# A change to a kernel

A Trainium2 kernel in raw Bass for eight cores. Each change is traced through the code before it is run; then its result is given, and at the end why.

## The inputs

The reference program's inputs, by name, type and shape, before any split over the cores:

~~~text
x: float32 [4, 256, 128]
ctx_1024: float32 [4, 512, 128]
L0_attn_wq: float32 [128, 8, 128]
L0_attn_wk: float32 [128, 8, 128]
L0_attn_wv: float32 [128, 8, 128]
L0_attn_wo: float32 [8, 128, 128]
L0_xattn_cos: float32 [512, 32]
L0_xattn_sin: float32 [512, 32]
L0_xattn_ln_lat_g: float32 [128]
L0_xattn_ln_lat_b: float32 [128]
L0_xattn_ln_ctx_g: float32 [128]
L0_xattn_ln_ctx_b: float32 [128]
L0_xattn_Wq: float32 [128, 1024]
L0_xattn_Wkv: float32 [128, 2048]
L0_xattn_Wo: float32 [1024, 128]
L0_xattn_bo: float32 [128]
L0_ffn_ln1_w: float32 [128]
L0_ffn_ln1_b: float32 [128]
L0_ffn_ln2_w: float32 [128]
L0_ffn_ln2_b: float32 [128]
L0_ffn_Wqkv: float32 [128, 384]
L0_ffn_bqkv: float32 [384]
L0_ffn_Wo: float32 [128, 128]
L0_ffn_bo: float32 [128]
L0_ffn_gate_W: float32 [128, 8]
L0_ffn_fc1_w: float32 [8, 512, 128]
L0_ffn_fc1_b: float32 [8, 512]
L0_ffn_fc2_w: float32 [8, 128, 512]
L0_ffn_fc2_b: float32 [8, 128]
~~~

## The kernel

This version passes the check below. Parts that the changes do not touch are left out, as marked.

~~~python
from collections import namedtuple
from contextlib import ExitStack
import numpy as np
import concourse.bass as bass
from concourse import mybir
F32 = mybir.dt.float32
F32R = mybir.dt.float32r
BF16 = mybir.dt.bfloat16
U32 = mybir.dt.uint32
ALU = mybir.AluOpType
ACT = mybir.ActivationFunctionType
AX = mybir.AxisListType
CORES = 8
P = 128
D = 128
B, S = 4, 256
NT = S // P
SC = 512
CT = SC // P
AH = 8
XH, XD = 16, 64
XQ = XH // 4
XS = 2 * XQ
FH, FD = 16, 8
FG = FH // 4
E, FF = 8, 512
FT = FF // P
EPS = 1e-5
MASKED = -1e30
CLIP_LO, CLIP_HI = float(np.exp(np.float32(-11.0))), float(np.exp(np.float32(11.0)))
C_ID, C_MASK, C_IOTA, C_LOW = 0, P, 3 * P, 3 * P + E
N_CONST = C_LOW + 2
V_CTX, V_LAT, V_LN1, V_LN2, V_BQ, V_BK = 0, 2, 4, 6, 8, 8 + FG
N_VEC = V_BK + FG
W1, W2, WB = 0, FF, 2 * FF
N_EXP = 2 * FF + FT
Norm = namedtuple("Norm", "raw stats eps rstd out stat mv r n")
Norm2 = namedtuple("Norm2", "sum raw stats eps rstd out first stat mv v r")
def wait(eng, sem, n):
    if n > 0:
        eng.wait_ge(sem, n)
def build_program(nc, a, out):
    with ExitStack() as ctx:
        build(nc, ctx, a, out)
def build(nc, ctx, a, out):
    def sb(name, shape, dt=F32):
        return ctx.enter_context(nc.sbuf_tensor(name, shape, dt))
    def sem(name):
        return ctx.enter_context(nc.semaphore(name))
    def sems(text):
        return [sem(n) for n in text.split()]
    PS = ctx.enter_context(nc.psum_tensor("PS", [P, 8, 512], F32))
    def bank(i):
        return PS[:, i, :]
    def mm3(pe, o, w_hi, w_lo, m_hi, m_lo, start=True, stop=True):
        pe.matmul(o, w_hi, m_hi, start=start, stop=False)
        pe.matmul(o, w_hi, m_lo, start=False, stop=False)
        return pe.matmul(o, w_lo, m_hi, start=False, stop=stop)
    def keep_clock(pe, n, o):
        for _ in range(n):
            pe.matmul(o, idle[:, 0:P], idle[:], start=True, stop=True)
    idle = sb("idle", [P, 512], BF16)
    const = sb("const", [P, N_CONST])
    ident = const[:, C_ID:C_ID + P]
    ident16 = sb("ident16", [P, P], BF16)
    mask16 = sb("mask16", [P, 4, P], BF16)
    vec = sb("vec", [P, N_VEC])
    qk_bias = sb("qk_bias", [P, 2, FG])
    low_bias = sb("low_bias", [P, 2, FG])
    euler = sb("euler", [P, 1])
    rows = sb("rows", [P, 3, D])
    half = sb("half", [P, CT])
    warm = sb("warm", [P, CT])
    zero = sb("zero", [P, 1])
    c_mean = sb("c_mean", [P, CT])
    x_tok = sb("x_tok", [P, NT, D])
    resid = sb("resid", [P, NT, D])
    x1 = sb("x1", [P, NT, D])
    x2 = sb("x2", [P, NT, D])
    norm = sb("norm", [P, NT, D])
    ctx_tok = sb("ctx_tok", [P, CT, D])
    xT = sb("xT", [P, S])
    xT_hi, xT_lo = sb("xT_hi", [P, S], F32R), sb("xT_lo", [P, S], F32R)
    cT = sb("cT", [P, SC])
    cT_hi, cT_lo = sb("cT_hi", [P, SC], F32R), sb("cT_lo", [P, SC], F32R)
# ... lines 86 to 105 left out
    xw_hi, xw_lo = sb("xw_hi", [P, 2048], F32R), sb("xw_lo", [P, 2048], F32R)
    xwq = sb("xwq", [P, XH * XD])
    xv = sb("xv", [P, CT, XH, 2, 32])
    qS = sb("qS", [P, 2, 2 * S])
    ones = sb("ones", [P, 32])
    xs = sb("xs", [P, 2, 4, S])
    xs_b = sb("xs_b", [P, 4, S])
    k_term = xs[:, 1].rearrange("p (a i) n -> p a (i n)", a=2)
    xrd = sb("xrd", [P, S])
    OT = v_sb[:].rearrange("p t (u n) -> p (t u) n", n=S)
    x_wo = sb("x_wo", [P, 2 * XQ, D])
    f_wqk = sb("f_wqk", [P, 2 * FG * P])
    f_wv = sb("f_wv", [P, D])
    f_wo = sb("f_wo", [P, FG, D])
    fT = sb("fT", [P, S])
    f_hi, f_st = sb("f_hi", [P, FG, 3 * P], F32R), sb("f_st", [P, FG, 3 * P], F32R)
    fv = xv[:].rearrange("p t h a d -> p (t h a d)")[:, 0:NT * FH * 32]\
        .rearrange("p (t h d) -> p t h d", t=NT, h=FH)
    fs = arena_x[:, 0:2048].rearrange("p (b h n) -> p b h n", b=2, h=4)
    fpT = arena_x[:, 2048:4096].rearrange("p (b j n) -> p b j n", b=2, j=8)
    fmx, fden, frd = (sb(n, [P, 2, 4]) for n in ("fmx", "fden", "frd"))
    foT = sb("foT", [P, 2, P])
    gate_w = sb("gate_w", [P, E])
    fc2_b = sb("fc2_b", [E, D])
    x3 = sb("x3", [P, 1, D])
    res3 = sb("res3", [P, D])
    n3 = sb("n3", [P, 1, D])
    nT = sb("nT", [P, P])
    gl, top, topf, gw, g1, g2, gates = (sb(n, [P, w]) for n, w in (
        ("gl", E), ("top", 8), ("topf", 2), ("gw", 4), ("g1", E), ("g2", E), ("gates", E)))
    topi = sb("topi", [P, 8], U32)
# ... lines 137 to 146 left out
    LATE = 16 * 8
    def norm_of(name, n):
        return Norm(*(sem(f"{name}_{s}") for s in ("raw", "stats", "eps", "rstd", "out")),
                    sb(f"{name}_stat", [P, n, 6]), sb(f"{name}_mv", [P, n, 2]),
                    sb(f"{name}_r", [P, n]), n)
    def norm2_of(name):
        return Norm2(*(sem(f"{name}_{s}") for s in ("sum", "raw", "stats", "eps", "rstd", "out", "first")),
                     sb(f"{name}_stat", [P, NT, 6]), sb(f"{name}_mv", [P, NT, 2]),
                     sb(f"{name}_v", [P, 2, NT]), sb(f"{name}_r", [P, 2, NT]))
    ln_c, ln_3, ln_o = (norm_of(*x) for x in (("lnc", CT), ("ln3", 1), ("lno", 1)))
    ln_1, ln_2 = norm2_of("ln1"), norm2_of("ln2")
    def ln_stats(dve, ln, src):
        for t in range(ln.n):
            dve.bn_stats(ln.stat[:, t, :], src[:, t, :]).then_inc(ln.raw, 1)
        for t in range(ln.n):
            dve.wait_ge(ln.raw, t + 1)
            dve.bn_aggr(ln.mv[:, t, :], ln.stat[:, t, :]).then_inc(ln.stats, 1)
        dve.wait_ge(ln.stats, ln.n)
        dve.tensor_scalar(ln.r[:], ln.mv[:, :, 1], EPS, None, ALU.add).then_inc(ln.eps, 1)
    def ln_rstd(pool, ln):
        pool.wait_ge(ln.eps, 1)
        pool.tensor_tensor(ln.r[:], ln.r[:], half[:, 0:ln.n], ALU.pow).then_inc(ln.rstd, 1)
    def ln_apply(dve, ln, src, dst):
        dve.wait_ge(ln.rstd, 1)
        for t in range(ln.n):
            dve.tensor_scalar(dst[:, t, :], src[:, t, :], ln.mv[:, t, 0:1], ln.r[:, t:t + 1],
                              ALU.subtract, ALU.mult).then_inc(ln.out, 1)
    def ln2_stats(dve, ln, src):
        for t in range(NT):
            dve.wait_ge(ln.sum, t + 1)
            dve.bn_stats(ln.stat[:, t, :], src[:, t, :]).then_inc(ln.raw, 1)
        for t in range(NT):
            dve.wait_ge(ln.raw, t + 1)
            dve.bn_aggr(ln.mv[:, t, :], ln.stat[:, t, :]).then_inc(ln.stats, 1)
        dve.wait_ge(ln.stats, NT)
        dve.tensor_scalar(ln.v[:, 0, :], ln.mv[:, :, 1], 1.0 + EPS, EPS * EPS, ALU.mult, ALU.add).then_inc(ln.eps, 1)
        dve.tensor_scalar(ln.v[:, 1, :], ln.mv[:, :, 1], EPS, None, ALU.add).then_inc(ln.eps, 1)
    def ln2_rstd(pool, ln, i):
        pool.wait_ge(ln.eps, i + 1)
        pool.tensor_tensor(ln.r[:, i, :], ln.v[:, i, :], half[:, 0:NT], ALU.pow).then_inc(ln.rstd, 1)
    def ln2_apply(dve, ln, i, src, dst, tiles, done):
        dve.wait_ge(ln.rstd, i + 1)
        for t in range(tiles):
            dve.tensor_scalar(dst[:, t, :], src[:, t, :], ln.mv[:, t, 0:1], ln.r[:, i, t:t + 1],
                              ALU.subtract, ALU.mult).then_inc(done, 1)
    p_warm, p_mask, p_xT, p_idle, p_half, p_zero = sems("p_warm p_mask p_xT p_idle p_half p_zero")
    a_whi, a_wlo, a_whi2, a_wlo2, a_W, a_wvhi, a_wvlo, a_V, a_vsb = sems(
# ... lines 194 to 200 left out
    x_Q, x_qT, x_S, x_exp, x_clip, x_s2, x_O, x_D, x_rd, x_on, x_Y = sems(
        "x_Q x_qT x_S x_exp x_clip x_s2 x_O x_D x_rd x_on x_Y")
    f_wq, f_qb, f_lb, f_T, f_act, f_QK, f_V, f_hid, f_std, f_zero, f_vsb, m2_x2b = sems(
        "f_wq f_qb f_lb f_T f_act f_QK f_V f_hid f_std f_zero f_vsb m2_x2b")
    g_S, g_max, g_exp, g_rd, g_prob, g_PT, g_pTa, g_pTv, g_O, g_oT, g_Y = sems(
        "g_S g_max g_exp g_rd g_prob g_PT g_pTa g_pTv g_O g_oT g_Y")
# ... lines 207 to 209 left out
    KV = [("key", 0, 0), ("key", 0, 1), ("key", 1, 0), ("key", 1, 1), ("value", 0, 0), ("value", 0, 1),
          ("value", 0, 2), ("key", 2, 0), ("value", 0, 3), ("key", 2, 1), ("value", 1, 0), ("value", 1, 1),
          ("key", 3, 0), ("value", 1, 2), ("key", 3, 1), ("value", 1, 3)]
    KV_BANK = [2] * 7 + [7, 0, 1, 2, 0, 7, 0, 2, 0]
    KV_MID = {8: 6, 9: 8}
    KV_END = {2: 0, 3: 1, 4: 2, 5: 3, 6: 4, 7: 5, 8: 7, 9: 9, 10: 10}
    KV_NORM, KV_LATE = range(11, 15), range(15, 16)
    KV_DVE = [j for j, (kind, n, _) in enumerate(KV) if kind == "key" and n >= 2]
    KV_ACT = [j for j in range(len(KV)) if j not in KV_DVE]
    XK, XV = 0, 1024
    XW_CHUNKS = [XK, XK + 512, XV, XV + 512]
    POOL_ROPE = {4: ((0, 0), (0, 1)), 5: ((0, 2),), 6: ((0, 3), (0, 4)), 7: ((0, 5), (1, 0)), 8: ((1, 1),),
                 9: ((1, 2), (1, 3)), 10: ((1, 4), (1, 5))}
    POOL_XW = {1: 0, 3: 1, 5: 2, 8: 3}
    def out_bank(n):
        return (7, 2)[n % 2]
    def query_place(n, part):
        return (1 - part, 0) if n == 0 else (1, part * S)
    def kv_columns(j):
        kind, n, part = KV[j]
        return slice(XK + 256 * n + P * part, XK + 256 * n + P * part + P) if kind == "key" else \
            slice(XV + 512 * n, XV + 512 * n + 512)
    IDLE_START, IDLE_LN2, IDLE_T, IDLE_S, IDLE_LN3 = 10, 10, 3, 6, 8
    COPY_ACT = (0, 1)
    QK_BANK = (0, 1, 2, 7)
    AW_PARTS = [(0, 256), (256, 512), (512, 1024), (1024, 1536), (1536, 2048)]
    def aw_step(k):
        return {1: 3, 3: 4}.get(k)
    def xw_step(k):
        return {1: 0, 3: 1, 4: 2, 6: 3}.get(k)
    with nc.Block() as block:
        @block.sync
        def _(sp):
            sp.dma_start(xT[:], a["xT"]).then_inc(in_xT, 16)
            def aw_part(c):
                sp.dma_start(aw[:, c * 512:(c + 1) * 512], a["a_w"][c]).then_inc(in_aw[c], 16)
            def xw_part(c):
                cs = slice(c * 512, c * 512 + 512)
                sp.dma_start(xw[:, cs], a["x_w"][:, cs]).then_inc(in_xw[c], 16)
            def wvo_part(g):
                sp.dma_start(awvo[:, g], a["a_wvo"][g]).then_inc(in_wvo[g], 16)
# ... lines 251 to 267 left out
            sp.dma_start(x_wo[:], a["x_wo"]).then_inc(in_late, 16)
            sp.dma_start(f_wqk[:], a["f_wqk"]).then_inc(in_late, 16)
            sp.dma_start(f_wv[:], a["f_wv"]).then_inc(in_late, 16)
            sp.dma_start(f_wo[:], a["f_wo"]).then_inc(in_late, 16)
# ... lines 272 to 280 left out
        def _(pe):
            QK, CB, SB, PT, YB, WV = 0, 2, 3, 5, 6, 7
            def drained(j):
                if j in KV_DVE:
                    pe.wait_ge(x_kprod, KV_DVE.index(j) + 1)
                else:
                    pe.wait_ge(x_kvout, KV_ACT.index(j) + 1)
            def kv_tile(j):
# ... lines 289 to 300 left out
                if KV[j][0] == "key":
                    mm3(pe, bank(KV_BANK[j]), xw_hi[:, ws], xw_lo[:, ws], cT_hi[:], cT_lo[:]).then_inc(x_kv, 1)
                else:
                    t = slice(KV[j][2] * P, KV[j][2] * P + P)
                    mm3(pe, bank(KV_BANK[j]), cT_hi[:, t], cT_lo[:, t], xw_hi[:, ws], xw_lo[:, ws]).then_inc(x_kv, 1)
            def value_output_weights(g):
                pe.wait_ge(in_wvo[g], 16)
                wait(pe, a_vsb, 2 * g)
                for j in range(4):
                    last = pe.matmul(PS[:, WV, j * P:(j + 1) * P], awvo[:, g, 0, j, :], awvo[:, g, 1, j, :],
                                     start=True, stop=True)
                last.then_inc(a_W, 1)
            pe.wait_ge(p_idle, 1)
            keep_clock(pe, IDLE_START, bank(YB))
            for k in range(AH + 4):
                for u in ((0, 1) if k == 0 else (k + 1,)):
                    if u < AH:
                        pe.wait_ge(p_xT, 2)
                        pe.wait_ge(*((a_wlo, min(u + 1, 3)) if u < 4 else (a_wlo2, u // 2 - 1)))
                        wait(pe, a_rot, u - 1)
                        for j in range(2):
# ... lines 322 to 345 left out
                if k in (2, 3, 6, 7):
# ... lines 347 to 349 left out
                    ts = slice(t * P, (t + 1) * P)
                    mm3(pe, bank(WV), xT_hi[:, ts], xT_lo[:, ts], wvo_hi[:], wvo_lo[:]).then_inc(a_V, 1)
                if k in KV_MID:
                    kv_tile(KV_MID[k])
                u = k - 1
                if 0 <= u < AH:
# ... lines 356 to 362 left out
                    pe.matmul(s[:, S:3 * P], q[:, P:S], kk[:, P:S], start=False, stop=True,
                              skip_group_check=True).then_inc(a_S, 1)
                if k == 1:
                    pe.wait_ge(ln_c.out, CT)
# ... lines 367 to 372 left out
            YB, QB, SB = 0, 1, 3
# ... lines 374 to 380 left out
            def queries(n):
                pe.wait_ge(l_act, 1)
                pe.wait_ge(in_late, LATE)
                wait(pe, x_qT, 2 * n)
                wait(pe, x_rd, n - 1)
                for part in range(2):
                    w = (2 * n + part) * P
                    b, c = query_place(n, part)
                    if (n, part) == (0, 1):
                        drained(13)
                    pe.matmul(PS[:, b, c:c + S], xwq[:, w:w + P], lT[:],
                              start=True, stop=True, skip_group_check=True).then_inc(x_Q, 1)
            def scores(s):
                n, j = s // 2, s % 2
# ... lines 395 to 442 left out
            def outputs(n):
                pe.wait_ge(x_kvout, len(KV_ACT))
                for part in range(2):
                    u = 2 * n + part
                    pe.wait_ge(x_on, u + 1)
                    for t in range(NT):
                        last = pe.matmul(PS[:, YB, t * D:(t + 1) * D], OT[:, u, t * P:(t + 1) * P], x_wo[:, u, :],
                                         start=(u == 0 and t == 0), stop=(u == 2 * XQ - 1), skip_group_check=True)
                last.then_inc(x_Y, 1)
            queries(0)
# ... lines 453 to 465 left out
                if s % 2 == 0 and 0 < s < XS:
                    denominators(s // 2 - 1)
                if s % 2 == 1 and s >= 3:
                    outputs((s - 3) // 2)
            outputs(XQ - 1)
            TB, VB, SB, PT, OB, YB = 7, 2, 3, 0, 2, 7
            keep_clock(pe, IDLE_LN2, bank(TB))
            for t in range(NT):
                pe.wait_ge(ln_2.out, t + 1)
                last = pe.transpose(PS[:, TB, t * P:(t + 1) * P], norm[:, t, :], ident)
            last.then_inc(f_T, 1)
            keep_clock(pe, IDLE_T, bank(QK_BANK[0]))
            def group(g):
                pe.wait_ge(f_act, 1)
                pe.wait_ge(f_wq, 1)
                pe.matmul(PS[:, QK_BANK[g], 0:P], f_wqk[:, g * P:(g + 1) * P], fT[:, 0:P], start=True, stop=True)
                pe.matmul(PS[:, QK_BANK[g], P:3 * P], f_wqk[:, (FG + g) * P:(FG + g + 1) * P], fT[:],
                          start=True, stop=True).then_inc(f_QK, 1)
            def group_scores(g, p):
                pe.wait_ge(f_std, g + 1)
                wait(pe, g_exp, 4 * (g - 1) + 2 * p + 2)
                for hh in (2 * p, 2 * p + 1):
                    pe.matmul(PS[:, SB + hh, 0:S], ident16[:], mask16[:, 0:2, :], start=True, stop=False,
                              skip_group_check=True)
                for hh in (2 * p, 2 * p + 1):
                    r = slice(32 * hh, 32 * hh + 32)
                    last = pe.matmul(PS[:, SB + hh, 0:S], f_st[r, g, 0:P], f_st[r, g, P:3 * P],
                                     start=False, stop=True, skip_group_check=True)
                last.then_inc(g_S, 1)
            def group_probs(g, p):
                wait(pe, (g_pTa, g_pTv)[p], g)
                pe.wait_ge(f_std, p + 1)
                pe.wait_ge(g_prob, 2 * g + p + 1)
                for j in range(4):
                    last = pe.transpose(PS[:, PT + p, j * P:(j + 1) * P],
                                        fs[:, g % 2, 2 * p + j // 2, (j % 2) * P:(j % 2 + 1) * P], ident)
                last.then_inc(g_PT, 1)
            for g in range(FG):
                group(g)
            def group_outputs(g):
                pe.wait_ge(f_vsb, 1)
                pe.wait_ge(f_std, FG)
                wait(pe, g_oT, g)
                for hh in range(4):
                    pe.wait_ge((g_pTa, g_pTv)[hh // 2], g + 1)
                    for t in range(NT):
                        last = pe.matmul(PS[32 * hh:32 * hh + 32, OB, 0:P], fv[:, t, 4 * g + hh, :],
                                         fpT[:, g % 2, 2 * hh + t, :], start=(t == 0), stop=(t == NT - 1),
                                         skip_group_check=True)
                last.then_inc(g_O, 1)
            for k in range(FG + 3):
                for p in range(2):
                    if k < FG and (k < 2 or p == 1):
                        group_scores(k, p)
                    if k == FG and p == 1:
                        group_outputs(FG - 2)
                    if 0 <= k - 1 < FG:
                        group_probs(k - 1, p)
                if k == 0:
                    keep_clock(pe, IDLE_S, bank(PT))
                if 2 <= k + 1 < FG:
                    group_scores(k + 1, 0)
                if k == 1:
                    pe.wait_ge(f_std, 3)
                    for t in range(NT):
                        last = pe.matmul(PS[:, VB, t * D:(t + 1) * D], fT[:, t * P:(t + 1) * P], f_wv[:],
                                         start=True, stop=True)
                    last.then_inc(f_V, 1)
                g = k - 3
                if 0 <= g < FG:
                    pe.wait_ge(g_oT, g + 1)
                    pe.matmul(PS[:, YB, 0:D], foT[:, g % 2, :], f_wo[:, g, :], start=(g == 0),
                              stop=(g == FG - 1)).then_inc(g_Y, 1)
                g = k - 2
                if 0 <= g < FG and k != FG:
                    group_outputs(g)
            HB, EB, GB, TB, BB = 0, (2, 3, 7), 4, 5, 6
            keep_clock(pe, IDLE_LN3, bank(TB))
            pe.wait_ge(ln_3.out, 1)
            pe.transpose(PS[:, TB, 0:P], n3[:, 0, :], ident).then_inc(d_T, 1)
            keep_clock(pe, IDLE_T, bank(HB))
            pe.wait_ge(d_nT, 1)
            pe.wait_ge(in_ex, 16 * E)
            for k in range(E + 1):
                if k < E:
                    wait(pe, e_gelu, FT * (k - 1))
                    for f in range(FT):
                        last = pe.matmul(PS[:, HB + k % 2, f * P:(f + 1) * P],
                                         experts[:, k, W1 + f * P:W1 + (f + 1) * P], nT[:], start=True, stop=True)
                    last.then_inc(e_H, 1)
                if k == 0:
                    pe.matmul(PS[:, GB, 0:E], nT[:], gate_w[:], start=True, stop=True).then_inc(d_G, 1)
                if k == 2:
                    pe.wait_ge(d_g, 3)
# ... lines 560 to 570 left out
                if k == 2:
                    pe.wait_ge(d_gTs, 1)
                    pe.matmul(PS[:, BB, 0:D], gT[:], fc2_b[:], start=True, stop=True).then_inc(d_B, 1)
        @block.scalar
        def _(act):
            act.wait_ge(p_half, 1)
            act.activation(warm[:], half[:], ACT.Exp).then_inc(p_warm, 1)
            act.dma_start(const[:], a["const"]).then_inc(in_const, 16)
            act.dma_start(vec[:], a["vec"]).then_inc(in_vec, 16)
            def split_aw(c):
                cs = slice(*AW_PARTS[c])
                act.wait_ge(in_aw[max(c - 1, 0)], 16)
                act.copy(aw_hi[:, cs], aw[:, cs]).then_inc(a_whi2, 1)
# ... lines 584 to 589 left out
            def kv_out(j):
                kind, n, st = KV[j]
                if j in KV_DVE:
                    return
                act.wait_ge(x_kv, j + 1)
                if kind == "key":
                    act.copy(kT[:, n, st, :], bank(KV_BANK[j])).then_inc(x_kvout, 1)
                else:
                    act.copy(xv[:, st, 8 * n:8 * n + 8, :, :],
                             bank(KV_BANK[j]).rearrange("p (h a d) -> p h a d", h=8, a=2)).then_inc(x_kvout, 1)
            CB, SB, PT, WV = 2, 3, 5, 7
            def high_wvo(g):
                act.wait_ge(a_W, g + 1)
                act.copy(wvo_hi[:], bank(WV)).then_inc(a_wvhi, 1)
            split_aw(2)
            act.wait_ge(c_neg, 1)
# ... lines 606 to 608 left out
            for k in range(AH + 3):
# ... lines 610 to 618 left out
                if 0 <= u < AH:
                    act.wait_ge(a_PT, u + 1)
                    wait(act, a_PV, u - 1)
                    act.copy(pT[:, u % 2, :], PS[:, PT, 0:3 * P]).then_inc(a_pT, 1)
                if aw_step(k) is not None:
                    split_aw(aw_step(k))
                if k == 4:
                    high_wvo(1)
                if k in (2, 3, 6, 7):
                    g, t = k // 4, k % 2
                    act.wait_ge(a_V, 2 * g + t + 1)
                    act.copy(v_sb[:, t, g * 512:(g + 1) * 512], bank(WV)).then_inc(a_vsb, 1)
                if k == 0:
                    act.wait_ge(ln_c.rstd, 1)
                    act.wait_ge(p_zero, 1)
                    for t in range(CT):
                        act.wait_ge(c_sub, t + 1)
                        act.activation(ctx_tok[:, t, :], ctx_tok[:, t, :], ACT.Identity, bias=zero[:],
                                       scale=ln_c.r[:, t:t + 1]).then_inc(ln_c.out, 1)
                if k == 1:
                    act.wait_ge(c_T, 1)
                    act.wait_ge(in_vec, 16)
                    act.activation(cT[:], bank(CB), ACT.Identity, bias=vec[:, V_CTX + 1:V_CTX + 2],
                                   scale=vec[:, V_CTX:V_CTX + 1]).then_inc(c_act, 1)
                    act.wait_ge(c_act, 1)
                    act.copy(cT_hi[:], cT[:]).then_inc(c_hi, 1)
# ... lines 645 to 653 left out
            QB, SB = 1, 3
            for j in KV_NORM:
                kv_out(j)
            def queries_copy(n, parts):
                act.wait_ge(x_Q, 2 * n + parts.stop)
                wait(act, x_S, 2 * n - 2)
                w = (parts.stop - parts.start) * S
                b, c = query_place(n, parts.start)
                act.copy(qS[:, n % 2, parts.start * S:parts.stop * S], PS[:, b, c:c + w])\
                    .then_inc(x_qT, parts.stop - parts.start)
            act.wait_ge(l_T, 1)
            act.activation(lT[:], PS[:, QB, 0:S], ACT.Identity, bias=vec[:, V_LAT + 1:V_LAT + 2],
                           scale=vec[:, V_LAT:V_LAT + 1]).then_inc(l_act, 1)
            queries_copy(0, slice(0, 1))
            queries_copy(0, slice(1, 2))
            for s in range(XS):
                for m in range(2):
# ... lines 671 to 673 left out
                        act.wait_ge(x_s2, 2 * (s - 2) + m + 1)
                    act.activation(xp[:, s % 2, 2 * m:2 * m + 2, :, :].rearrange("p i c n -> p (i c n)"),
                                   PS[:, SB + 2 * m:SB + 2 * m + 2, :].rearrange("p a n -> p (a n)"),
                                   ACT.Exp, scale=XD ** -0.5).then_inc(x_exp, 1)
                if s == 0:
                    for j in KV_LATE:
                        kv_out(j)
                    queries_copy(1, slice(0, 2))
                if s % 2 == 1 and 1 < s // 2 + 1 < XQ:
                    queries_copy(s // 2 + 1, slice(0, 2))
            TB, SB, PT, OB = 7, 3, 0, 2
            act.wait_ge(f_T, 1)
            act.activation(fT[:], PS[:, TB, 0:S], ACT.Identity, bias=vec[:, V_LN1 + 1:V_LN1 + 2],
                           scale=vec[:, V_LN1:V_LN1 + 1]).then_inc(f_act, 1)
            def high(g):
                act.wait_ge(f_lb, 2)
                act.wait_ge(f_QK, g + 1)
                for j, cols in enumerate((slice(0, P), slice(P, 3 * P))):
                    act.activation(f_hi[:, g, cols], PS[:, QK_BANK[g], cols], ACT.Identity,
                                   bias=low_bias[:, j, g:g + 1], scale=const[:, C_LOW + j:C_LOW + j + 1])\
                       .then_inc(f_hid, 1)
            for g in range(FG - 1):
                high(g)
            for k in range(FG + 2):
                for p in range(2):
                    if k < FG:
                        for hh in (2 * p, 2 * p + 1):
                            act.wait_ge(g_max, 2 * k + p + 1)
                            wait(act, g_PT, 2 * (k - 1))
                            act.activation(fs[:, k % 2, hh, :], PS[:, SB + hh, 0:S], ACT.Exp,
                                           bias=fmx[:, k % 2, hh:hh + 1], accum_out=fden[:, k % 2, hh:hh + 1])\
                               .then_inc(g_exp, 1)
                    g = k - 1
                    if p == 0 and 0 <= g < FG:
                        act.wait_ge(g_PT, 2 * g + 1)
                        wait(act, g_O, g - 1)
                        act.copy(fpT[:, g % 2, 0:4, :].rearrange("p a b -> p (a b)"), bank(PT)).then_inc(g_pTa, 1)
                    if p == 1 and 0 <= g < FG and g in COPY_ACT:
                        act.wait_ge(g_PT, 2 * g + 2)
                        act.copy(fpT[:, g % 2, 4:8, :].rearrange("p a b -> p (a b)"), bank(PT + 1)).then_inc(g_pTv, 1)
                if k == 0:
                    high(FG - 1)
# ... lines 716 to 721 left out
            HB, TB = 0, 5
            act.wait_ge(d_T, 1)
            act.activation(nT[:], PS[:, TB, 0:P], ACT.Identity, bias=vec[:, V_LN2 + 1:V_LN2 + 2],
                           scale=vec[:, V_LN2:V_LN2 + 1]).then_inc(d_nT, 1)
            for e in range(E):
                wait(act, e_Y, e - 1)
                act.wait_ge(e_H, e + 1)
                for f in range(FT):
                    act.activation(hT[:, e % 2, f, :], PS[:, HB + e % 2, f * P:(f + 1) * P], ACT.Gelu,
                                   bias=experts[:, e, WB + f:WB + f + 1]).then_inc(e_gelu, 1)
                if e == 1:
                    act.wait_ge(d_gT, 1)
                    act.copy(gT[:], PS[0:E, TB, 0:P]).then_inc(d_gTs, 1)
        @block.vector
        def _(dve):
# ... lines 737 to 740 left out
            def low_aw(c):
                cs = slice(*AW_PARTS[c])
                dve.tensor_tensor(aw_lo[:, cs], aw[:, cs], aw_hi[:, cs].bitcast(F32), ALU.subtract)\
                   .then_inc(a_wlo, 1)
# ... lines 745 to 750 left out
            QK, SB, YB, WV = 0, 3, 6, 7
            def key_products(n, part):
                j = KV.index(("key", n, part))
                dve.wait_ge(x_kv, j + 1)
                dve.wait_ge(in_cs, 32)
                raw = bank(KV_BANK[j])
                dve.tensor_tensor(kT[:, n, part, :], raw, x_cos[:], ALU.mult)
                wait(dve, x_ksum, 2 * n - 1 + part if n > 2 else 0)
                dve.tensor_tensor(k_t2[:, part, :], raw, x_sin[:], ALU.mult).then_inc(x_kprod, 1)
            for k in range(AH + 3):
                u = k - 2
# ... lines 762 to 782 left out
                if k == 0:
# ... lines 784 to 786 left out
                    ln_stats(dve, ln_c, ctx_tok)
                    dve.tensor_scalar(c_mean[:], ln_c.mv[:, :, 0], -1.0, None, ALU.mult).then_inc(c_neg, 1)
                if k == 2:
                    dve.wait_ge(c_hi, 1)
# ... lines 791 to 794 left out
                if 0 <= u < AH:
# ... lines 796 to 799 left out
                    for i in range(2):
                        cols = slice(S * i, S + P * i)
                        dve.tensor_scalar(prob[:, u % 2, cols], PS[:, SB + u % 2, cols], rden[:, u % 2, i:i + 1],
                                          None, ALU.mult).then_inc(a_prob, 1)
                if k in (1, 4):
                    dve.wait_ge(a_wvhi, k // 4 + 1)
                    dve.tensor_tensor(wvo_lo[:], bank(WV), wvo_hi[:].bitcast(F32), ALU.subtract).then_inc(a_wvlo, 1)
                if k == AH + 2:
                    key_products(2, 1)
# ... lines 809 to 811 left out
            for t in range(NT):
                dve.tensor_tensor(total[:, t, :], total[:, t, :], x_tok[:, t, :], ALU.add).then_inc(ln_1.sum, 1)
            ln2_stats(dve, ln_1, total)
            ln2_apply(dve, ln_1, 0, total, norm, NT, ln_1.out)
            dve.tensor_copy(resid[:], total).then_inc(l_res, 1)
            YB, QB = 0, 1
            for part in range(2):
                key_products(3, part)
            def clip(s, m):
                dve.wait_ge(x_exp, 2 * s + m + 1)
                p = xp[:, s % 2, 2 * m:2 * m + 2, :, :].rearrange("p i c n -> p (i c n)")
                dve.tensor_scalar(p, p, CLIP_LO, CLIP_HI, ALU.max, ALU.min).then_inc(x_clip, 1)
            def normalise(n, pieces):
                dve.wait_ge(x_D, n + 1)
                dve.reciprocal(xrd[:], PS[:, QB, 0:S]).then_inc(x_rd, 1)
                dve.wait_ge(x_rd, n + 1)
                dve.wait_ge(x_O, 2 * n + 2)
                w = 2 // pieces
                for part in range(0, 2, w):
                    dve.tensor_tensor(OT[:, 2 * n + part:2 * n + part + w, :],
                                      PS[:, out_bank(n), part * S:(part + w) * S]
                                      .rearrange("p (w n) -> p w n", w=w),
                                      xrd[:].unsqueeze(1).to_broadcast([P, w, S]), ALU.mult).then_inc(x_on, w)
            for s in range(XS):
                if s % 2 == 1 and s >= 3:
                    normalise((s - 3) // 2, 1)
                for m in range(2):
                    clip(s, m)
                if s == XS - 2:
                    ln2_apply(dve, ln_1, 1, resid, x1, NT, ln_1.first)
            normalise(XQ - 1, 2)
            dve.wait_ge(x_Y, XQ)
            dve.wait_ge(m_x1b, 1)
            for t in range(NT):
                dve.tensor_tensor(resid[:, t, :], PS[:, YB, t * D:(t + 1) * D], x1[:, t, :], ALU.add)\
                   .then_inc(ln_2.sum, 1)
            ln2_stats(dve, ln_2, resid)
            ln2_apply(dve, ln_2, 0, resid, norm, NT, ln_2.out)
            ln2_apply(dve, ln_2, 1, resid, x2, 1, ln_2.first)
            SB, PT, VB, YB = 3, 0, 2, 7
            def stack(g):
                dve.wait_ge(f_qb, 2)
                dve.wait_ge(f_hid, 2 * g + 2)
                for j, cols in enumerate((slice(0, P), slice(P, 3 * P))):
                    last = dve.scalar_tensor_tensor(f_st[:, g, cols], PS[:, QK_BANK[g], cols],
                                                    qk_bias[:, j, g:g + 1], f_hi[:, g, cols].bitcast(F32),
                                                    ALU.add, ALU.subtract)
                last.then_inc(f_std, 1)
            def group_max(g, p):
                hs = slice(2 * p, 2 * p + 2)
                dve.wait_ge(g_S, 2 * g + p + 1)
                dve.tensor_reduce(fmx[:, g % 2, hs], PS[:, SB + 2 * p:SB + 2 * p + 2, 0:S], AX.X, ALU.max,
                                  negate=True).then_inc(g_max, 1)
            def group_norm(g, p):
                hs = slice(2 * p, 2 * p + 2)
                dve.wait_ge(g_exp, 4 * g + 2 * p + 2)
                dve.reciprocal(frd[:, g % 2, hs], fden[:, g % 2, hs]).then_inc(g_rd, 1)
                dve.wait_ge(g_rd, 2 * g + p + 1)
                for hh in (2 * p, 2 * p + 1):
                    last = dve.tensor_scalar(fs[:, g % 2, hh, :], fs[:, g % 2, hh, :],
                                             frd[:, g % 2, hh:hh + 1], None, ALU.mult)
                last.then_inc(g_prob, 1)
            def values():
                dve.wait_ge(f_V, 1)
                dve.wait_ge(f_zero, 1)
                dve.tensor_tensor(fv[:, :, :, 0:FD],
                                  PS[:, VB, 0:S].rearrange("p (t h d) -> p t h d", t=NT, d=FD),
                                  rows[:, 2, :].rearrange("p (h d) -> p h d", d=FD).unsqueeze(1)
                                  .to_broadcast([P, NT, FH, FD]), ALU.add).then_inc(f_vsb, 1)
            stack(0)
            stack(1)
            for k in range(FG + 1):
                g = k - 1
                if k < FG:
                    group_max(k, 0)
                if 0 <= g:
                    group_norm(g, 1)
                if k < FG:
                    group_max(k, 1)
                if k == 0:
                    stack(2)
                if k == 2:
                    stack(3)
                    values()
                if k < FG:
                    group_norm(k, 0)
                if 0 <= g and g not in COPY_ACT:
                    dve.wait_ge(g_PT, 2 * g + 2)
                    wait(dve, g_O, g - 1)
                    dve.tensor_copy(fpT[:, g % 2, 4:8, :].rearrange("p a b -> p (a b)"), bank(PT + 1))\
                       .then_inc(g_pTv, 1)
            dve.wait_ge(g_Y, FG)
            dve.wait_ge(m2_x2b, 1)
            dve.tensor_tensor(x3[:, 0, :], PS[:, YB, 0:D], resid[:, 0, :], ALU.add).then_inc(d_x3, 1)
            dve.wait_ge(d_x3, 1)
            ln_stats(dve, ln_3, x3)
            ln_apply(dve, ln_3, x3, n3)
            GB, BB, EB = 4, 6, (2, 3, 7)
# ... lines 910 to 918 left out
            dve.wait_ge(d_e, 1)
            dve.tensor_scalar(gw[:, 3:4], gw[:, 1:2], 1.0, None, ALU.add).then_inc(d_w, 1)
            dve.wait_ge(d_w, 2)
            dve.reciprocal(gw[:, 2:3], gw[:, 3:4]).then_inc(d_w, 1)
            dve.wait_ge(d_w, 3)
            dve.tensor_tensor(gw[:, 3:4], gw[:, 1:2], gw[:, 2:3], ALU.mult).then_inc(d_w, 1)
            dve.wait_ge(d_w, 4)
            dve.wait_ge(d_tf, 1)
            for i, g in enumerate((g1, g2)):
                dve.tensor_scalar(g[:], const[:, C_IOTA:C_IOTA + E], topf[:, i:i + 1], gw[:, 2 + i:3 + i],
                                  ALU.is_equal, ALU.mult).then_inc(d_g, 1)
            dve.wait_ge(d_g, 2)
            dve.tensor_tensor(gates[:], g1[:], g2[:], ALU.add).then_inc(d_g, 1)
            dve.wait_ge(d_B, 1)
            dve.wait_ge(d_res, 1)
            dve.tensor_tensor(acc[:, 0, :], PS[:, BB, 0:D], res3[:], ALU.add).then_inc(e_acc, 1)
            for e in range(E):
                dve.wait_ge(e_Y, e + 1)
                dve.wait_ge(e_acc, e + 1)
                dve.scalar_tensor_tensor(acc[:, 0, :], PS[:, EB[e % 3], 0:D], gates[:, e:e + 1], acc[:, 0, :],
                                         ALU.mult, ALU.add).then_inc(e_acc, 1)
            dve.wait_ge(e_acc, E + 1)
            ln_stats(dve, ln_o, acc)
            ln_apply(dve, ln_o, acc, y_out)
        @block.gpsimd
        def _(pool):
            def low_aw(c):
                cs = slice(*AW_PARTS[c])
                pool.wait_ge(a_whi2, c - 1)
                pool.tensor_tensor(aw_lo[:, cs], aw[:, cs], aw_hi[:, cs].bitcast(F32), ALU.subtract)\
                    .then_inc(a_wlo2, 1)
            def key_rope(n, part):
                raw_a, raw_b = kT[:, n, 0, :], kT[:, n, 1, :]
                if part in (0, 1):
                    pool.wait_ge(x_kvout, KV_ACT.index(KV.index(("key", n, part))) + 1)
                    pool.wait_ge(in_cs, 32)
                    wait(pool, x_ksum, 2 * n - part)
                    pool.tensor_tensor(k_term[:, part, :], kT[:, n, part, :], x_sin[:], ALU.mult).then_inc(x_pt, 1)
                elif part in (2, 3):
                    pool.wait_ge(x_pt, 4 * n + part - 1)
# ... lines 959 to 963 left out
            def key_sums(n, which, term):
                if which == 0:
                    pool.tensor_tensor(kT[:, n, 1, :], kT[:, n, 1, :], term[:, 0, :], ALU.add).then_inc(x_ksum, 1)
                else:
                    pool.tensor_tensor(kT[:, n, 0, :], kT[:, n, 0, :], term[:, 1, :], ALU.subtract)\
                        .then_inc(x_ksum, 1)
# ... lines 970 to 975 left out
            for k in range(AH + 3):
                if k == 1:
                    ln_rstd(pool, ln_c)
                if k < AH:
                    pool.wait_ge(a_rot, k + 1)
                    pool.tensor_tensor(rot[:, k % 2, 0, :], rot[:, k % 2, 0, :], rot[:, k % 2, 1, :], ALU.add)\
                        .then_inc(a_sum, 1)
                if k > 0 and aw_step(k) is not None:
                    low_aw(aw_step(k))
                if k in POOL_XW:
# ... lines 986 to 997 left out
            for s in range(XS - 1):
# ... lines 999 to 1001 left out
                for m in range(2):
                    hs = slice(2 * m, 2 * m + 2)
                    pool.wait_ge(x_clip, 2 * s + m + 1)
                    wait(pool, x_D, n - 1 + j)
                    to = xs[:, n % 2, hs, :] if j == 0 else xs_b[:, hs, :]
                    pool.tensor_tensor(to, xp[:, s % 2, hs, 0, :], xp[:, s % 2, hs, 1, :], ALU.add).then_inc(x_s2, 1)
            pool.wait_ge(in_vec, 16)
            pool.wait_ge(in_late, LATE)
            pool.tensor_scalar(f_wqk[:, 0:FG * P], f_wqk[:, 0:FG * P], FD ** -0.5, None, ALU.mult).then_inc(f_wq, 1)
            pool.tensor_scalar(qk_bias[:, 0, :], vec[:, V_BQ:V_BQ + FG], FD ** -0.5, None, ALU.mult).then_inc(f_qb, 1)
            pool.tensor_copy(qk_bias[:, 1, :], vec[:, V_BK:V_BK + FG]).then_inc(f_qb, 1)
            pool.wait_ge(f_qb, 2)
            for j in range(2):
                pool.tensor_scalar(low_bias[:, j, :], qk_bias[:, j, :], const[:, C_LOW + j:C_LOW + j + 1], None,
                                   ALU.mult).then_inc(f_lb, 1)
            pool.wait_ge(ln_1.first, NT)
            pool.wait_ge(in_late, LATE)
            pool.tensor_tensor(x1[:], x1[:], rows[:, 0:1, :].to_broadcast([P, NT, D]), ALU.add).then_inc(m_x1b, 1)
            pool.wait_ge(x_O, XS)
            pool.memset(fv[:], 0.0).then_inc(f_zero, 1)
            for i in range(2):
                ln2_rstd(pool, ln_2, i)
            pool.wait_ge(ln_2.first, 1)
            pool.tensor_tensor(resid[:, 0, :], x2[:, 0, :], rows[:, 1, :], ALU.add).then_inc(m2_x2b, 1)
            ln_rstd(pool, ln_3)
            pool.wait_ge(d_w, 1)
            pool.tensor_tensor(gw[:, 1:2], euler[:], gw[:, 0:1], ALU.pow).then_inc(d_e, 1)
            pool.tensor_tensor(res3[:], x2[:, 0, :], x3[:, 0, :], ALU.add).then_inc(d_res, 1)
            ln_rstd(pool, ln_o)
def constants(h):
    c = np.zeros((P, N_CONST), np.float32)
    c[:, C_ID:C_ID + P] = np.eye(P)
    c[:, C_MASK:C_MASK + P] = np.where(np.arange(P)[:, None] < np.arange(P)[None, :], MASKED, 0.0)
    c[:, C_MASK + P:C_MASK + 2 * P] = 0.0 if h else MASKED
    c[:, C_IOTA:C_IOTA + E] = np.arange(E)
    part = np.arange(P) % 32 // FD
    c[:, C_LOW], c[:, C_LOW + 1] = part % 2, part // 2
    half = D // 2
    freq = np.power(np.float32(10000.0), -np.arange(half, dtype=np.float32) / np.float32(half))
    ang = np.arange(S, dtype=np.float32)[:, None] * freq.astype(np.float32)[None, :]
    cos, sin = np.cos(ang), np.sin(ang)
    root = np.float32(1.0 / D)
    cos = (np.concatenate([cos, cos], 1) * np.sqrt(root)).reshape(NT, P, D)
    sin = (np.concatenate([sin, -sin], 1) * np.sqrt(root)).reshape(NT, P, D)
    rope = np.stack([t[[h, 1 - h]].reshape(S, D).T for t in (cos, sin)], 1).astype(np.float32)
    return c, rope
def kernel(**x):
    import concourse.bacc as bacc
    from concourse.bass_utils import run_bass_kernel_spmd
    x = {k: np.asarray(v) for k, v in x.items()}
    def tiles(v):
        return v.reshape(-1, P, v.shape[-1]).transpose(1, 0, 2)
    wqk = np.concatenate([x["L0_attn_wq"], x["L0_attn_wk"]], 2).reshape(D, 4, 512).transpose(1, 0, 2)
    wkv = x["L0_xattn_Wkv"]
    def halves(w):
        return w.reshape(D, XQ, 4, 2, XD // 2).transpose(0, 1, 3, 2, 4).reshape(D, XH * XD)
# ... lines 1058 to 1067 left out
    shared = {
        "x_cos": np.tile(x["L0_xattn_cos"].T, (4, 1)),
        "x_sin": np.tile(x["L0_xattn_sin"].T, (4, 1)),
        "vec": np.concatenate([np.stack([x["L0_xattn_ln_ctx_g"], x["L0_xattn_ln_ctx_b"],
                                         x["L0_xattn_ln_lat_g"], x["L0_xattn_ln_lat_b"],
                                         x["L0_ffn_ln1_w"], x["L0_ffn_ln1_b"],
# ... lines 1074 to 1090 left out
    for core in range(CORES):
        b, h = divmod(core, 2)
        const, rope = constants(h)
# ... lines 1094 to 1103 left out
    a = {k: nc.dram_tensor("in_" + k, v.shape, mybir.dt.from_np(v.dtype), kind="ExternalInput").ap()
         for k, v in maps[0].items()}
    out = nc.dram_tensor("out_dram", (P, D), F32, kind="ExternalOutput").ap()
# ... lines 1107 to 1111 left out
~~~

## The check

Each version is built for the chip and then run in the instruction-level simulator with its race detector on. The run must end, and the outputs must be finite and agree with the reference within bounds. A version can fail by a data race, a semaphore race, a deadlock, NaN or inf, wrong values, a read of memory that it has not written, or a refusal by the build. The simulator fills memory that was never written with NaN and refuses most reads of bytes that still belong to an earlier tile. The race detector takes semaphore waits and drains, with what follows from them, as order. Queue order serves between TensorE's matmuls and transposes, except in the row-tile case below; on another engine it does not order a compute instruction's write after an earlier compute instruction's read, whatever the distance. It also counts as data races, when nothing orders them, two engines on one PSUM bank and 32-partition quadrant, reads included; two matmuls from different row tiles of one tiling mode into one bank and quadrant; and two Pool instructions in which different Q7 cores both read or both write the same 16 partitions, the cores being counted from each operand's start partition. A wait on an engine's compute instruction covers its earlier compute instructions. Most reads of SBUF or PSUM bytes last written under another tensor's name are refused, padding included.

## Change 1, to the kernel above

~~~diff
--- before.py
+++ after.py
@@ -29,7 +29,8 @@
 MASKED = -1e30
 CLIP_LO, CLIP_HI = float(np.exp(np.float32(-11.0))), float(np.exp(np.float32(11.0)))
 C_ID, C_MASK, C_IOTA, C_LOW = 0, P, 3 * P, 3 * P + E
-N_CONST = C_LOW + 2
+C_FIRST = C_LOW + 2
+N_CONST = C_FIRST + 1
 V_CTX, V_LAT, V_LN1, V_LN2, V_BQ, V_BK = 0, 2, 4, 6, 8, 8 + FG
 N_VEC = V_BK + FG
 W1, W2, WB = 0, FF, 2 * FF
@@ -67,6 +68,7 @@
     vec = sb("vec", [P, N_VEC])
     qk_bias = sb("qk_bias", [P, 2, FG])
     low_bias = sb("low_bias", [P, 2, FG])
+    first_bias = sb("first_bias", [P, 1])
     euler = sb("euler", [P, 1])
     rows = sb("rows", [P, 3, D])
     half = sb("half", [P, CT])
@@ -118,7 +120,8 @@
     f_wv = sb("f_wv", [P, D])
     f_wo = sb("f_wo", [P, FG, D])
     fT = sb("fT", [P, S])
-    f_hi, f_st = sb("f_hi", [P, FG, 3 * P], F32R), sb("f_st", [P, FG, 3 * P], F32R)
+    f_hi, f_st = sb("f_hi", [P, FG - 1, 3 * P], F32R), sb("f_st", [P, FG - 1, 3 * P], F32R)
+    f_q0, f_k0 = sb("f_q0", [P, P]), sb("f_k0", [P, S])
     fv = xv[:].rearrange("p t h a d -> p (t h a d)")[:, 0:NT * FH * 32]\
         .rearrange("p (t h d) -> p t h d", t=NT, h=FH)
     fs = arena_x[:, 0:2048].rearrange("p (b h n) -> p b h n", b=2, h=4)
@@ -478,19 +481,23 @@
             def group(g):
                 pe.wait_ge(f_act, 1)
                 pe.wait_ge(f_wq, 1)
-                pe.matmul(PS[:, QK_BANK[g], 0:P], f_wqk[:, g * P:(g + 1) * P], fT[:, 0:P], start=True, stop=True)
+                q_bank = SB + 3 if g == 0 else QK_BANK[g]
+                pe.matmul(PS[:, q_bank, 0:P], f_wqk[:, g * P:(g + 1) * P], fT[:, 0:P], start=True, stop=True)
                 pe.matmul(PS[:, QK_BANK[g], P:3 * P], f_wqk[:, (FG + g) * P:(FG + g + 1) * P], fT[:],
                           start=True, stop=True).then_inc(f_QK, 1)
             def group_scores(g, p):
                 pe.wait_ge(f_std, g + 1)
+                if g == 0:
+                    pe.wait_ge(f_hid, 1)
                 wait(pe, g_exp, 4 * (g - 1) + 2 * p + 2)
                 for hh in (2 * p, 2 * p + 1):
                     pe.matmul(PS[:, SB + hh, 0:S], ident16[:], mask16[:, 0:2, :], start=True, stop=False,
                               skip_group_check=True)
                 for hh in (2 * p, 2 * p + 1):
                     r = slice(32 * hh, 32 * hh + 32)
-                    last = pe.matmul(PS[:, SB + hh, 0:S], f_st[r, g, 0:P], f_st[r, g, P:3 * P],
-                                     start=False, stop=True, skip_group_check=True)
+                    q, kk = (f_q0[r, :], f_k0[r, :]) if g == 0 else \
+                        (f_st[r, g - 1, 0:P], f_st[r, g - 1, P:3 * P])
+                    last = pe.matmul(PS[:, SB + hh, 0:S], q, kk, start=False, stop=True, skip_group_check=True)
                 last.then_inc(g_S, 1)
             def group_probs(g, p):
                 wait(pe, (g_pTa, g_pTv)[p], g)
@@ -500,7 +507,7 @@
                     last = pe.transpose(PS[:, PT + p, j * P:(j + 1) * P],
                                         fs[:, g % 2, 2 * p + j // 2, (j % 2) * P:(j % 2 + 1) * P], ident)
                 last.then_inc(g_PT, 1)
-            for g in range(FG):
+            for g in (0, 1):
                 group(g)
             def group_outputs(g):
                 pe.wait_ge(f_vsb, 1)
@@ -522,7 +529,9 @@
                     if 0 <= k - 1 < FG:
                         group_probs(k - 1, p)
                 if k == 0:
-                    keep_clock(pe, IDLE_S, bank(PT))
+                    group(2)
+                    group(3)
+                    keep_clock(pe, IDLE_S, bank(PT + 1))
                 if 2 <= k + 1 < FG:
                     group_scores(k + 1, 0)
                 if k == 1:
@@ -686,13 +695,16 @@
             act.activation(fT[:], PS[:, TB, 0:S], ACT.Identity, bias=vec[:, V_LN1 + 1:V_LN1 + 2],
                            scale=vec[:, V_LN1:V_LN1 + 1]).then_inc(f_act, 1)
             def high(g):
-                act.wait_ge(f_lb, 2)
                 act.wait_ge(f_QK, g + 1)
                 for j, cols in enumerate((slice(0, P), slice(P, 3 * P))):
-                    act.activation(f_hi[:, g, cols], PS[:, QK_BANK[g], cols], ACT.Identity,
+                    act.activation(f_hi[:, g - 1, cols], PS[:, QK_BANK[g], cols], ACT.Identity,
                                    bias=low_bias[:, j, g:g + 1], scale=const[:, C_LOW + j:C_LOW + j + 1])\
                        .then_inc(f_hid, 1)
-            for g in range(FG - 1):
+            act.wait_ge(f_lb, 3)
+            act.wait_ge(f_QK, 1)
+            act.activation(f_q0[:], PS[:, SB + 3, 0:P], ACT.Identity, bias=first_bias[:],
+                           scale=const[:, C_FIRST:C_FIRST + 1]).then_inc(f_hid, 1)
+            for g in (1, 2):
                 high(g)
             for k in range(FG + 2):
                 for p in range(2):
@@ -850,11 +862,10 @@
             ln2_apply(dve, ln_2, 1, resid, x2, 1, ln_2.first)
             SB, PT, VB, YB = 3, 0, 2, 7
             def stack(g):
-                dve.wait_ge(f_qb, 2)
-                dve.wait_ge(f_hid, 2 * g + 2)
+                dve.wait_ge(f_hid, 2 * g + 1)
                 for j, cols in enumerate((slice(0, P), slice(P, 3 * P))):
-                    last = dve.scalar_tensor_tensor(f_st[:, g, cols], PS[:, QK_BANK[g], cols],
-                                                    qk_bias[:, j, g:g + 1], f_hi[:, g, cols].bitcast(F32),
+                    last = dve.scalar_tensor_tensor(f_st[:, g - 1, cols], PS[:, QK_BANK[g], cols],
+                                                    qk_bias[:, j, g:g + 1], f_hi[:, g - 1, cols].bitcast(F32),
                                                     ALU.add, ALU.subtract)
                 last.then_inc(f_std, 1)
             def group_max(g, p):
@@ -878,7 +889,9 @@
                                   PS[:, VB, 0:S].rearrange("p (t h d) -> p t h d", t=NT, d=FD),
                                   rows[:, 2, :].rearrange("p (h d) -> p h d", d=FD).unsqueeze(1)
                                   .to_broadcast([P, NT, FH, FD]), ALU.add).then_inc(f_vsb, 1)
-            stack(0)
+            dve.wait_ge(f_qb, 2)
+            dve.wait_ge(f_QK, 1)
+            dve.tensor_scalar(f_k0[:], PS[:, QK_BANK[0], P:3 * P], qk_bias[:, 1, 0:1], None, ALU.add).then_inc(f_std, 1)
             stack(1)
             for k in range(FG + 1):
                 g = k - 1
@@ -1014,6 +1027,8 @@
             for j in range(2):
                 pool.tensor_scalar(low_bias[:, j, :], qk_bias[:, j, :], const[:, C_LOW + j:C_LOW + j + 1], None,
                                    ALU.mult).then_inc(f_lb, 1)
+            pool.tensor_tensor(first_bias[:], qk_bias[:, 0, 0:1], const[:, C_FIRST:C_FIRST + 1], ALU.mult)\
+                .then_inc(f_lb, 1)
             pool.wait_ge(ln_1.first, NT)
             pool.wait_ge(in_late, LATE)
             pool.tensor_tensor(x1[:], x1[:], rows[:, 0:1, :].to_broadcast([P, NT, D]), ALU.add).then_inc(m_x1b, 1)
@@ -1036,6 +1051,7 @@
     c[:, C_IOTA:C_IOTA + E] = np.arange(E)
     part = np.arange(P) % 32 // FD
     c[:, C_LOW], c[:, C_LOW + 1] = part % 2, part // 2
+    c[:, C_FIRST] = part == 0
     half = D // 2
     freq = np.power(np.float32(10000.0), -np.arange(half, dtype=np.float32) / np.float32(half))
     ang = np.arange(S, dtype=np.float32)[:, None] * freq.astype(np.float32)[None, :]
~~~

### Trace

**Step 1. The diff, hunk by hunk.**
- Constants: `C_FIRST = C_LOW + 2`, and `N_CONST` grows by one column.
- `first_bias` [P, 1] is new.
- `f_hi` and `f_st` shrink to FG - 1 = 3 groups. `f_q0` [P, 128] and `f_k0` [P, 256] are new, in fp32.
- PE `group(g)`: the queries of group 0 go to bank `SB + 3`.
- PE `group_scores`: an extra `f_hid` wait for g = 0. Operands are `f_q0`/`f_k0` for g = 0, otherwise index g - 1.
- The first `group` loop covers 0 and 1 only. `group(2)` and `group(3)` move behind the scores of k = 0.
- `keep_clock` there moves from `bank(PT)` to `bank(PT + 1)`.
- ACT: `high` indexes g - 1, an activation writes `f_q0`, and the `f_lb` wait becomes 3.
- DVE: `stack` waits `f_hid` 2g + 1. `stack(0)` becomes a `tensor_scalar` into `f_k0`.
- Pool: `first_bias` is computed and raises `f_lb` a third time.
- Host: column `C_FIRST` holds `part == 0`.

**Step 2. Constants and mathematics of group 0.** `constants` allocates `(P, N_CONST)`, so the host array and `const` grow together. In each 32-row strip, `f_q0` is (q + bias) where part == 0 and zero elsewhere, because the scale is the mask and `first_bias` is bias times mask. `f_k0` is raw plus bias in all four parts. The old scheme summed (hi + lo)(hi + lo) over the four parts, each carrying the same 8 values. The new product counts q·k once, in fp32. The values agree.

**Step 3. Operands and space.** `f_hi` and `f_st` together lose 2 × 384 × 4 = 3072 bytes per partition, while the new tiles add 512 + 1024, so the sum falls. The score matmul takes fp32 [32, 128] and fp32 [32, 256], both starting at partition 32·hh, with output N = 256 in one bank. The four row tiles write banks 3, 4, 5 and 6 separately, so no two share a bank. The DVE `tensor_scalar` has one PSUM tensor and a pointer scalar. Pool touches only SBUF. All are legal forms.

**Step 4. Pool counts.** `f_lb` rises to 1 and 2 in the j loop, then to 3 for `first_bias`. Its operand `qk_bias` is covered by `pool.wait_ge(f_qb, 2)`. ACT waits `f_lb` 3 once, before `f_q0` and every `high`. DVE waits `f_qb` 2 before `f_k0`, which also serves the later `stack` calls.

**Step 5. `f_hid` and `f_std`.** ACT raises `f_hid` to 1 for `f_q0`; `high(1)` makes 3, `high(2)` 5, `high(3)` 7. `stack(g)` waits 2g + 1, giving 3, 5 and 7, which match. `f_std` goes to 1 with `f_k0`, then 2, 3, 4 for the three stacks. `group_scores(g)` waits g + 1. Group 0 also waits `f_hid` 1, which `f_q0` supplies. Each semaphore has a single incrementing engine.

**Step 6. Bank 6 for the first queries.** In this part of PE, `TB, VB, SB, PT, OB, YB = 7, 2, 3, 0, 2, 7`, so `q_bank` = 6. Its last earlier users are the cross-attention scores, read by ACT's Exp. `group(0)` waits `f_act` 1, whose instruction follows all those Exps on ACT. The overwriter is `group_scores(0, 1)` at hh = 3; its `pe.wait_ge(f_hid, 1)` covers the ACT read. Bank 0, with the keys of group 0, is read by DVE alone and is released by `f_std` 1.

**Step 7. Does moving groups 2 and 3 deadlock?** `stack(1)` needs `high(1)`, which needs `f_QK` 2, issued before the loop. ACT's `high(2)` waits `f_QK` 3. PE reaches `group(2)` after `group_scores(0, 0)` and `(0, 1)`, which need only `f_std` 1 and `f_hid` 1. `f_q0` comes before `high(2)` on ACT and `f_k0` before `stack(1)` on DVE. ACT then runs the Exps for k = 0 and `high(3)` with `f_QK` 4, and `stack(3)` at DVE k = 2 gets `f_hid` 7. No cycle appears. Banks 2 and 7 were free at the old position, and nothing between writes them: the scores use 3 to 6.

**Step 8. The `keep_clock` target.** The PE order at k = 0 is:
- `group(0)`, `group(1)` before the loop;
- `group_scores(0, 0)`, `group_scores(0, 1)`;
- `group(2)`, `group(3)`;
- `keep_clock(pe, IDLE_S, bank(PT + 1))`, with PT = 0: six 512-column matmuls with `start=True` into bank 1.

`QK_BANK = (0, 1, 2, 7)`, so bank 1 columns 0:384 hold the queries and keys of group 1. Their readers are `high(1)` on ACT and `stack(1)` on DVE. Is either read ordered before the idle matmuls?

PE's waits up to this point are `f_act` 1, `f_wq` 1, `f_std` 1 and `f_hid` 1. The `g_exp` wait has n = -2 for p = 0 and 0 for p = 1, and `wait` emits nothing for n ≤ 0. `f_std` 1 is met by `f_k0`, which DVE issues before `stack(1)`. `f_hid` 1 is met by `f_q0`, which ACT issues before `high(1)`. Neither count covers a read of bank 1: that takes `f_std` 2 for DVE (which through `f_hid` 3 also covers `high(1)`). The first PE wait for `f_std` 2 is in `group_scores(1, 0)` at k = 1, behind `keep_clock`. `group_probs(0, 1)`, the next writer of bank 1, likewise waits `f_std >= p + 1` = 2.

The write to bank 1 is thus unordered with both reads. It would also replace the data of group 1 if it came first. The Trainium skill's PSUM page counts a TensorE write against a ScalarE or VectorE read in one bank and quadrant as a collision.

**Step 9. Was the old target any different?** The old target, `bank(PT)` = bank 0, held group 0; `f_std` 1 from `stack(0)`, itself behind `f_hid` 2, covered both readers. The changed argument is what removes the cover.

**Step 10. Remaining places.** `VB` = 2 is written at k = 1 after `f_std` 3, which covers `stack(2)` and through it `high(2)`. `YB` = 7 is first written at k = 3, after `group_outputs` has waited `f_std` 4. Index g - 1 runs over 0 to 2 in `f_hi` and `f_st`, within shape.

**Step 11. Weighing.** The build should accept the kernel, and no deadlock is seen. The missing order in step 8 holds on every schedule, since no semaphore path joins `high(1)` or `stack(1)` to the idle matmuls. Corrupted scores of group 1 are possible but depend on timing, so they rank below the race. The forecast is a data race on PSUM bank 1 between the idle matmuls and the ACT and DVE reads of group 1.

Verdict before the run: it fails with a data race (chance of passing: 3 in 100).

### Result

The version failed with a data race.

~~~text
PsumBankConflict: PSUM bank conflict (core 0): PE WRITE(PS) and the earlier Activation READ(PS) both use PSUM bank 1, partitions 0-31, and nothing orders them: the earlier instruction is Activation instruction #91 and engine PE is only synchronized with Activation instructions through #89.
Prior Instruction I-1410 : ACT Activation out=[dt.float32r@f_hi_set+128:[[1152, 128], [1, 256]]] in=[dt.float32@PS_set+640:[[4096, 128], [1, 256]], dt.float32@low_bias_set+5:[[8, 128], [1, 1]], dt.float32@const_set+393:[[395, 128], [1, 1]], 0] func=ActivationFunctionType.Identity  update:S[f_hid]++1
Current Instruction I-914 :  PE Matmult out=[dt.float32@PS_set+512:[[4096, 128], [1, 512]]] in=[dt.bfloat16@idle_set:[[512, 128], [1, 512]], dt.bfloat16@idle_set:[[512, 128], [1, 128]]] start_tensor_calc=True stop_tensor_calc=True tile_size=(128, 128) tile_position=(0, 0) 
~~~

## Trying a fix

Step 8: PE #914 is the idle matmul at `PS+512`; ACT #91 is `high(1)`'s second read at `PS+640`, while `f_hid` 1 covers only #89, `f_q0`. The target must already be released: bank 0, by `f_std` 1. Waiting for `f_std` 2 would hold the idle matmuls behind `stack(1)`.

~~~diff
--- before.py
+++ after.py
@@ -532,5 +532,5 @@
                     group(2)
                     group(3)
-                    keep_clock(pe, IDLE_S, bank(PT + 1))
+                    keep_clock(pe, IDLE_S, bank(PT))
                 if 2 <= k + 1 < FG:
                     group_scores(k + 1, 0)
~~~

Bank 0 now holds only group 0's keys, read by DVE into `f_k0`; PE has waited `f_std` 1 before the idle matmuls, and `group_probs(0, 0)` rewrites the bank later in PE order. Bank 1 stays untouched until `f_std` 2. No count or space changes. What remains is a second fault hidden by the first, perhaps in bank 6 or the moved groups; the recounted waits show none, so a pass is likely. Chance of passing: 93 in 100.

The patched version passed the check.

The pass confirms that bank 0 is free for the idle matmuls once `f_std` 1 has arrived, and that the moved groups bring no second fault in the simulator; the patched version was not run on a chip. It cures the fault with no added wait. Only the new bank argument of `keep_clock` is given up. Keeping bank 1 behind `f_std` 2 would be another place to mend. In the try, "covers only #89" should read through #89, the earlier ACT instructions included.

## Why change 1 failed

The deciding rule comes from the check: two engines on one PSUM bank and quadrant need an order, reads included. Before the change the idle matmuls went to bank 0, and `f_std` 1 followed `stack(0)` and, through `f_hid` 2, `high(0)`.

A chip is exposed too: the PSUM page of the Trainium skill makes simultaneous access a hardware error with wrong reads, and an early idle matmul would overwrite group 1's data.

The trace in hindsight. Step 8 decided it. The message names the ACT half of the pair; the DVE half, `stack(1)`, is not reported but is unordered as well, since the first PE wait that covers it, for `f_std` 2, stands behind the idle matmuls. The pass of the patched version settles, for the simulator, the doubts on deadlock in step 7, on operand forms in step 3, on bank 6 in step 6 and on the values in step 2. Step 8 needed no left-out line; what steps 6 and 7 say of the earlier users of banks 2, 6 and 7 rests in part on left-out lines of PE.

To carry over. When a filler matmul is given another PSUM bank, or groups are reordered around it, list every read or write of that bank by another engine since its last real contents were written, and check that the waits already passed on PE cover those accesses, directly or through another engine's wait, and not merely the first group's.
